# A change to a kernel

A Trainium2 kernel in raw Bass. Each change is traced through the code before it is run; then its result is given, and at the end why.

## The inputs

From the reference program:

~~~python
kernel_name = 'mk_macaron_d1_jaxref_r8_2928b3'
~~~

The reference program's inputs, by name, type and shape:

~~~text
L0_attn_hidden_states: float32 [8, 256, 128]
L0_attn_Wq: float32 [128, 128]
L0_attn_Wk: float32 [128, 128]
L0_attn_Wv: float32 [128, 128]
L0_attn_conv_q: float32 [128, 4]
L0_attn_conv_k: float32 [128, 4]
L0_attn_conv_v: float32 [128, 4]
L0_attn_Wb: float32 [128, 4]
L0_attn_fir_s: float32 [128, 3]
L0_attn_fir_m: float32 [128, 15]
L0_attn_fir_l: float32 [128, 64]
L0_attn_gW1: float32 [2688, 256]
L0_attn_gb1: float32 [256]
L0_attn_gW2: float32 [256, 20]
L0_attn_gb2: float32 [20]
L0_attn_log_tau: float32 [4]
L0_attn_eps_logit: float32 [4, 5]
L0_attn_norm_w: float32 [32]
L0_attn_Wo: float32 [128, 128]
L0_ffn_w1_w: float32 [512, 128]
L0_ffn_w1_s: float32 [512]
L0_ffn_w2_w: float32 [512, 128]
L0_ffn_w2_s: float32 [512]
L0_ffn_h1_w: float32 [512, 512]
L0_ffn_h1_s: float32 [512]
L0_ffn_h2_w: float32 [512, 512]
L0_ffn_h2_s: float32 [512]
L0_ffn_w3_w: float32 [128, 512]
L0_ffn_w3_s: float32 [128]
~~~

## The kernel

This version passes the check below. Parts that the changes do not touch are left out, as marked.

~~~python
from contextlib import ExitStack
import concourse.bass as bass
from concourse import mybir
ALU = mybir.AluOpType
ACT = mybir.ActivationFunctionType
AX_X = mybir.AxisListType.X
F32 = mybir.dt.float32
F32R = mybir.dt.float32r
B, L, D, H, P = 8, 256, 128, 4, 5
DH = D // H
HID = 512
KT = HID // 128
TILE = 512
NT = B * L // TILE
NCH = L // DH
TAPS = 4
PAD = 4
HIST, WIN = 64, 96
LN_EPS, L2_EPS, RMS_EPS = 1e-5, 1e-6, 1e-5
NRING = 4
def ffn_steps(f):
    s = []
    for a in range(0, NT, 2):
        b = a + 1
        if a == 0:
            s += [("in", f, 0), ("in", f, 1)] if f == 0 else []
            s += [("mean", f, 0), ("mean", f, 1), ("var", f, 0), ("var", f, 1)]
        more = a + 2 < NT
        s += [("up", f, a), ("up", f, b)]
        if more and f == 0:
            s += [("in", f, a + 2), ("in", f, b + 2)]
        if more:
            s += [("mean", f, a + 2), ("mean", f, b + 2)]
        s += [("hid1", f, a), ("hid1", f, b)]
        if more:
            s += [("var", f, a + 2), ("var", f, b + 2)]
        s += [("hid2", f, a), ("hid2", f, b), ("down", f, a), ("down", f, b)]
        if f == 1:
            s += [("out", f, a), ("out", f, b)]
    return s
def att_steps():
    s = [("mean", 2, 0), ("mean", 2, 1), ("var", 2, 0), ("var", 2, 1)]
    for t in range(NT):
        s.append(("qkv", 2, t))
        if t + 2 < NT:
            s += [("mean", 2, t + 2), ("var", 2, t + 2)]
        if t:
            s.append(("sumsq", 2, t - 1))
    s.append(("sumsq", 2, NT - 1))
    s += [("vpath", 2, 0)]
    s += [("window", 2, i) for i in range(16)]
    s += [("token", 2, i) for i in range(12)]
    s += [("gram", 2, g) for g in range(2)]
    s += [("inverse", 2, 0)]
    s += [("fir", 2, i) for i in range(16)]
    s += [("chain", 2, n) for n in range(NCH)]
    s += [("stats", 2, 0)]
    for t in range(NT):
        s += [("gate", 2, t), ("logit", 2, t)]
    s += [("mix", 2, 0)]
    s += [("wo", 2, t) for t in range(NT)]
    return s
STEPS = ffn_steps(0) + att_steps() + ffn_steps(1)
RING_A = {"in": 1, "up": KT, "hid1": KT, "hid2": KT, "out": 1, "qkv": 4, "fir": 1, "gate": 2}
RING_D = {"mean": 1, "var": 1, "up": KT, "down": 1, "sumsq": 2, "gram": H, "logit": 1, "wo": 1}
def ring_of(step):
    kind, _, i = step
    if kind in ("window", "token"):
        return (1, 0) if i % 2 == 0 else (0, 1)
    return RING_A.get(kind, 0), RING_D.get(kind, 0)
def before(kinds, weight=lambda s: 1):
    out, n = {}, 0
    for s in STEPS:
        out[s] = n
        if s[0] in kinds:
            n += weight(s)
    return out, n
ANY = {s[0] for s in STEPS}
A_AT, A_ALL = before(ANY, lambda s: ring_of(s)[0])
D_AT, D_ALL = before(ANY, lambda s: ring_of(s)[1])
LAYERS = ("up", "hid1", "hid2")
SET_AT, _ = before(LAYERS)
USED_AT, _ = before(("hid1", "hid2", "down"))
USERS = [s for s in STEPS if s[0] in ("hid1", "hid2", "down")]
NORM_AT, _ = before(("mean",))
VAR_AT, _ = before(("var",))
STAT_ORDER = (4, 0, 1, 2, 3)
V = dict(s1=0, s2=4, g1=8, g2=12, s3=16, norm=17, ltau=18, gb2=19, gb1=20, epsl=22, share=27,
         atau=28, etau=29, eeps=30, lntau=35, s3h=36, itau=37, eps=38, rest=43, l2eps=44, lneps=45, rmseps=46,
         mtau=47, epsd=48)
NVEC = 28
ARENA = 38800
AO = dict(tinv=0, lmat=2048, tmp=4096, vt=5632, kq=13824, ktok=17920, vtok=19968,
          alt=22016, vpad=22016, paths=26112, kn=26112, vb=28160, ln=30208, kbtok=32256, ny=35328, u=37376,
          block=0, sq=4096, ssb=6144, st=8192, ot=10240, uexp=12288, wt=13312,
          stt=0, hid=2048, lg=4096, pl=6144, mix=0, o=2048, oc=8192, small=12288)
def program(nc, d, out):
    ctx = ExitStack()
    with ctx:
        def sb(name, shape, dt=F32, c=ctx):
            return c.enter_context(nc.sbuf_tensor(name, shape, dt))
        def sem(name):
            return ctx.enter_context(nc.semaphore(name))
        ps_a = [ctx.enter_context(nc.psum_tensor(f"ps_a{i}", [128, 512], F32)) for i in range(NRING)]
        ps_d = ctx.enter_context(nc.psum_tensor("ps_d", [128, NRING, 512], F32))
        x_t = sb("x_t", [128, B * L])
        ident = sb("ident", [128, 128])
        mean_w = sb("mean_w", [128, 128])
        head_w = sb("head_w", [128, 128])
        mask = sb("mask", [128, 2, DH])
        gate_x = sb("gate_x", [128, 2, 2 * D], F32R)
        gate_s = sb("gate_s", [128, 2 * D])
        gate_2 = sb("gate_2", [128, 2, 128])
        wo_w = sb("wo_w", [128, D])
        vec = sb("vec", [128, 56])
        toep = sb("toep", [128, 2, H, 8, WIN])
        c1 = ExitStack()
        w_f = [sb("w_f0", [128, 5632], F32R, c1)]
        conv_w = sb("conv_w", [128, 2, 13, 128], F32R, c1)
# ... lines 120 to 125 left out
        arena = sb("arena", [128, ARENA], F32, c2)
# ... lines 127 to 136 left out
        def at(name, *shape):
            n = 1
            for s in shape:
                n *= s
            v = arena[:, AO[name]:AO[name] + n]
            if len(shape) == 1:
                return v
            names = "abcdef"[:len(shape)]
            return v.rearrange(f"p ({' '.join(names)}) -> p {' '.join(names)}", **dict(zip(names, shape)))
        def ln_bufs(f):
            v = at("ln", 10, TILE) if f == 2 else fwork[f][:, 0:5120].rearrange("p (a b) -> p a b", a=10)
            return {k: v[:, 2 * i:2 * i + 2, :] for i, k in enumerate(("xc", "sq", "y", "t3", "u"))}
# ... lines 149 to 151 left out
        kq = at("kq", 2, 16, 128)
        kn = at("kn", 16, 128)
        vb = at("vb", 16, 128)
        vpad = at("vpad", B, HIST + L)
        vt = at("vt", 128, 2, 32)
        ktok = at("ktok", 16, 128)
        vtok = at("vtok", 16, 128)
        alt = at("alt", 2, H, NCH, 2, DH)
        lmat = at("lmat", 2, DH, DH)
        tinv = at("tinv", 2, DH, DH)
        tmp = at("tmp", 1024)
        block = at("block", 2, 8, 2, 128)
        paths = [at("paths", P, 64, DH)[:, p] for p in range(P)]
        kbtok = at("kbtok", 16, 128)
# ... lines 166 to 171 left out
        st = at("st", 64, 32)
# ... lines 173 to 187 left out
        S = {n: sem(n) for n in names}
# ... lines 189 to 198 left out
        ny = at("ny", 4, TILE)
        pall = at("paths", P, 64, DH)
        def vc(name, i=0, n=1):
            return vec[:, V[name] + i:V[name] + i + n]
        def tile(ap, t):
            return ap[:, t * TILE:(t + 1) * TILE]
        def chunked(ap, t):
            g, o = t // 2, 64 * (t % 2)
            return ap[:, NCH * g:NCH * g + NCH, o:o + 64].rearrange("p n (b t) -> p b n t", b=2)
        def plain(ap):
            return ap.rearrange("p (b n t) -> p b n t", b=2, n=NCH)
        def x_ready(e, f, t):
            if f == 0:
                e.wait_ge(S["act_a"], A_AT[("in", 0, t)] + 1)
            elif f == 2:
                e.wait_ge(S["dve_d"], D_AT[("down", 0, t)] + 1)
            else:
                e.wait_ge(S["dve_d"], D_AT[("wo", 2, t)] + 1)
        def part_entry(e, f):
            if f == 2:
                e.wait_ge(S["dve_d"], D_AT[("down", 0, NT - 1)] + 1)
                e.wait_ge(S["gate_sum"], 1)
                e.wait_ge(S["conv_round"], 1)
            if f == 1:
                e.wait_ge(S["dve_d"], D_AT[("wo", 2, NT - 1)] + 1)
        def set_free(e, j):
            if j >= 3:
                user = USERS[j - 3]
                if user[0] == "down":
                    e.wait_ge(S["pe_d"], D_AT[user] + 1)
                else:
                    e.wait_ge(S["pe_a"], A_AT[user] + KT)
        ENTRY = {("mean", 2, 0): 2, ("mean", 1, 0): 1}
        def load_weights(e, stage, first, rest):
            e.dma_start(stage[:, 0:512], d["w1"]).then_inc(first, 16)
            e.dma_start(stage[:, 512:1024], d["w2"]).then_inc(first, 16)
            for k, o in (("h1", 1024), ("h2", 3072)):
                e.dma_start(stage[:, o:o + 2048].rearrange("p (k n) -> p k n", k=KT),
                            d[k].rearrange("(k p) n -> p k n", p=128)).then_inc(rest, 16)
            e.dma_start(stage[:, 5120:5632].rearrange("p (k n) -> p k n", k=KT),
                        d["w3"].rearrange("(k p) n -> p k n", p=128)).then_inc(rest, 16)
        def load_toep(e, grp):
            for h in range(H):
                src = d["fir"][h * DH + 8 * grp:h * DH + 8 * grp + 8, :]
                rows = bass.AP(src.tensor, src.offset, [[3, WIN], [384, 8], [1, WIN]])
                e.dma_start(toep[0:WIN, grp % 2, h], rows).then_inc(S[f"ld_t{grp % 2}"], 16)
        blk = ctx.enter_context(nc.Block())
        @blk.sync
        def _(e):
# ... lines 248 to 261 left out
            for grp in (2, 3):
                e.wait_ge(S["pe_a"], A_AT[("fir", 2, 4 * (grp - 2) + 3)] + 1)
                load_toep(e, grp)
            e.wait_ge(S["act_o"], 2 * NCH)
            load_weights(e, wstage, S["ld_w2"], S["ld_w2"])
            for t in range(NT):
                e.wait_ge(S["act_a"], A_AT[("out", 1, t)] + 1)
                e.dma_start(out_dram[t], iobuf[1][:, t]).then_inc(S["st_out"], 16)
            e.wait_ge(S["st_out"], 16 * NT)
        @blk.gpsimd
        def _(e):
            step = [0]
            def own(ins):
                step[0] += 1
                ins.then_inc(S["pool_step"], 1)
                e.wait_ge(S["pool_step"], step[0])
# ... lines 278 to 294 left out
            e.memset(vec[:, 54:55], 0.0).then_inc(S["mask_done"], 1)
            e.wait_ge(S["ld_gate"], 16 * H * P)
            g = gtmp[:, :].rearrange("p (c n) -> p c n", c=DH)
            w = DH // 2
            while w:
                for h in range(H):
                    r = slice(32 * h, 32 * h + 4 * P)
                    dst = g[r, 0:w] if w > 1 else gate_s[r, :].rearrange("p (a n) -> p a n", a=1)
                    own(e.tensor_tensor(dst, g[r, 0:w], g[r, w:2 * w], ALU.add))
                w //= 2
            e.wait_ge(S["ld_vec"], 16)
            e.tensor_tensor(gate_s[:, :], gate_s[:, :], vc("share").to_broadcast([128, 2 * D]), ALU.mult
                            ).then_inc(S["gate_sum"], 1)
            part_entry(e, 2)
            own(e.memset(xnp[:, 0, :, 0:PAD].bitcast(F32), 0.0))
            own(e.memset(xnp[:, 1, :, 0:PAD].bitcast(F32), 0.0))
            own(e.memset(vpad[:, :, 0:HIST], 0.0))
            e.memset(vec[:, 54:55], 0.0).then_inc(S["pad_zero"], 1)
            e.wait_ge(S["dve_nrm"], NT)
            own(e.memset(tinv, 0.0))
            e.memset(at("tinv", 2, DH * DH)[:, :, 0:DH * DH:DH + 1], 1.0).then_inc(S["eye_done"], 1)
            e.wait_ge(S["inv_done"], 1)
            e.memset(at("block", 4096), 0.0).then_inc(S["block_zero"], 1)
            e.wait_ge(S["act_a"], A_AT[("fir", 2, 15)] + 1)
            e.memset(at("st", 2048), 0.0).then_inc(S["st_zero"], 1)
            e.wait_ge(S["ld_w2"], 16 * 5)
            e.tensor_copy(w_f[1][:, :], wstage[:, :]).then_inc(S["w2_round"], 1)
        @blk.scalar
        def _(e):
            step = [0]
            def own(ins):
                step[0] += 1
                ins.then_inc(S["act_step"], 1)
            def settle():
                e.wait_ge(S["act_step"], step[0])
            e.dma_start(vec[:, 0:NVEC], d["vec"]).then_inc(S["ld_vec"], 16)
            e.dma_start(proj, d["proj"].rearrange("p (i n) -> p i n", i=4)).then_inc(S["ld_proj"], 16)
            e.dma_start(taps, d["taps"].to_broadcast([128, 1536])).then_inc(S["ld_proj"], 16)
            e.dma_start(gx_s, d["gW1"][0:D, :]).then_inc(S["ld_proj"], 16)
            for a in range(2, NT):
                e.dma_start(iobuf[0][:, a], x_dram[a]).then_inc(S["ld_x2"], 16)
            e.dma_start(gate_2[:, :, :], d["gW2"].rearrange("(k p) n -> p k n", p=128)).then_inc(S["ld_late"], 16)
            e.dma_start(wo_w[:, :], d["Wo"]).then_inc(S["ld_late"], 16)
            e.wait_ge(S["ld_vec"], 16)
            own(e.activation(vc("atau"), vc("ltau"), ACT.Abs))
# ... lines 340 to 344 left out
            def blocks(n):
                if n >= 2:
                    e.wait_ge(S["pe_o"], 2 * (n - 1))
                for q in range(4):
                    r = slice(32 * q, 32 * q + 32)
                    e.activation(block[r, n % 2, :, :, r], alt[r, :, :, n].rearrange("p g h a t -> p (g h) a t"),
                                 ACT.Copy).then_inc(S["act_block"], 1)
            def plain_u(n, g):
                e.wait_ge(S["dve_u"], 2 * n + g + 1)
                if n:
                    e.wait_ge(S["pe_o"], 2 * (n - 1) + g + 1)
                e.activation(u_sb[:, g], ps_a[g][:, 0:128], ACT.Copy).then_inc(S["act_u"], 1)
            def output(n, g):
                e.wait_ge(S["pe_o"], 2 * n + g + 1)
                dst = o_t[:, :].rearrange("p (b t) -> p b t", b=B)[:, 4 * g:4 * g + 4, DH * n:DH * n + DH]
                e.activation(dst, ps_a[2 + g][:, 0:128].rearrange("p (b t) -> p b t", b=4), ACT.Copy
                             ).then_inc(S["act_o"], 1)
            def squares(q):
                if q >= 2:
                    e.wait_ge(S["dve_stat"], q - 1)
                p, half = STAT_ORDER[q // 2], q % 2
                e.activation(sq_p[:, half], paths[p][:, 32 * half:32 * half + 32], ACT.Square
                             ).then_inc(S["act_stat"], 1)
            for s in STEPS:
# ... lines 369 to 373 left out
                if kind == "in":
                    e.wait_ge(S["pe_a"], a + 1)
                    e.activation(tile(x_t, i), bank[:, :], ACT.Copy).then_inc(S["act_a"], 1)
                elif kind == "mean":
                    n = NORM_AT[s]
                    if n >= 2:
                        e.wait_ge(S["dve_xn"], n - 1)
                    e.wait_ge(S["dve_d"], dd + 1)
                    e.activation(lnb[f]["sq"][:, i % 2], lnb[f]["xc"][:, i % 2], ACT.Square).then_inc(S["act_sq"], 1)
                elif kind == "var":
                    e.wait_ge(S["pe_d"], dd + 1)
                    own(e.activation(lnb[f]["y"][:, i % 2], ps_d[:, dd % NRING], ACT.Abs_reciprocal_sqrt,
                                     bias=vc("lneps")))
                    settle()
                    e.activation(lnb[f]["sq"][:, i % 2], lnb[f]["y"][:, i % 2], ACT.Square).then_inc(S["act_t"], 1)
                elif kind == "up":
                    for m in range(KT):
                        gi = KT * SET_AT[s] + m
                        e.wait_ge(S["pe_a"], a + m + 1)
                        if gi >= 4:
                            e.wait_ge(S["dve_lo"], gi - 3)
                        e.activation(gbuf[f][:, gi % 4], ps_a[(a + m) % NRING][:, :], ACT.Silu,
                                     scale=vc("s1", m)).then_inc(S["act_a"], 1)
                elif kind in ("hid1", "hid2"):
                    j = SET_AT[s]
                    set_free(e, j)
                    for m in range(KT):
                        gi = KT * j + m
                        sc = vc("g1" if kind == "hid1" else "g2", m)
                        e.wait_ge(S["pe_a"], a + m + 1)
                        e.wait_ge(S["dve_lo"], gi - 3)
                        src = ps_a[(a + m) % NRING]
                        e.activation(gbuf[f][:, gi % 4], src[:, :], ACT.Gelu, scale=sc).then_inc(S["act_step"], 1)
                        step[0] += 1
                        e.activation(acts[f][:, j % 3, 0, m], src[:, :], ACT.Gelu, scale=sc).then_inc(S["act_a"], 1)
                elif kind == "qkv":
                    k2 = i % 2
                    if i >= 2:
                        e.wait_ge(S["dve_nrm"], i - 1)
                    else:
                        e.wait_ge(S["pad_zero"], 1)
                    for w in range(4):
                        e.wait_ge(S["pe_a"], a + w + 1)
                        src = ps_a[(a + w) % NRING][:, :]
                        if w == 2:
                            e.activation(vpad[:, 2 * i:2 * i + 2, HIST:HIST + L],
                                         src.rearrange("p (b t) -> p b t", b=2), ACT.Silu).then_inc(S["act_a"], 1)
                        elif w == 3:
                            e.activation(qs[:, 4 + k2], src, ACT.Tanh, scale=0.5).then_inc(S["act_a"], 1)
                        else:
                            e.activation(qs[:, 2 * w + k2], src, ACT.Silu).then_inc(S["act_a"], 1)
                    e.wait_ge(S["act_a"], a + 2)
                    for w in range(2):
                        e.activation(qs[:, 6 + 2 * w + k2], qs[:, 2 * w + k2], ACT.Square).then_inc(S["act_ss"], 1)
                elif kind == "sumsq":
                    for w in range(2):
                        y = ny[:, 2 * w + i % 2]
                        e.wait_ge(S["pe_d"], dd + w + 1)
                        own(e.activation(y, ps_d[:, (dd + w) % NRING], ACT.Abs_reciprocal_sqrt, bias=vc("l2eps")))
                        settle()
                        e.activation(qs[:, 6 + 2 * w + i % 2], y, ACT.Square).then_inc(S["act_nt"], 1)
                elif kind in ("window", "token") and ring_of(s)[0]:
                    e.wait_ge(S["pe_a"], a + 1)
                    if kind == "window":
                        half, b = i // 8, i % 8
                        e.activation(vt[0:WIN, :, half, 4 * b:4 * b + 4].rearrange("p c w -> p w c"),
                                     bank[0:WIN, :].rearrange("p (w c) -> p w c", w=4), ACT.Copy
                                     ).then_inc(S["act_a"], 1)
                    else:
                        dst = (ktok, vtok, kbtok)[i // 4][:, 4 * (i % 4):4 * (i % 4) + 4, :]
                        e.activation(dst, bank[:, :].rearrange("p (g c) -> p g c", g=4), ACT.Copy
                                     ).then_inc(S["act_a"], 1)
                elif kind == "fir":
                    e.wait_ge(S["pe_a"], a + 1)
                    dst = pall[:, 0:3, :, 2 * i:2 * i + 2][:, :, ::-1, :].rearrange("p f t c -> p c t f")
                    e.activation(dst, bank[:, 0:384].rearrange("p (c x f) -> p c x f", c=2, x=64), ACT.Copy
                                 ).then_inc(S["act_a"], 1)
                elif kind == "chain":
                    n = i
                    if n == 0:
                        e.wait_ge(S["block_zero"], 1)
                        blocks(0)
                    plain_u(n, 0)
                    if n + 1 < NCH:
                        blocks(n + 1)
                    if n:
                        output(n - 1, 1)
                    plain_u(n, 1)
                    output(n, 0)
                    if n + 1 < NCH:
                        for g in range(2):
                            e.wait_ge(S["pe_w"], 2 * n + g + 1)
                            if n >= 2:
                                e.wait_ge(S["pe_p"], 2 * (n - 1) + g + 1)
                            e.activation(w_t[:, (n + 1) % 2, g], ps_d[:, 2 + g, 0:128], ACT.Copy, scale=-1.0
                                         ).then_inc(S["act_w"], 1)
                    else:
                        output(n, 1)
                    squares(n)
                elif kind == "stats":
                    e.wait_ge(S["path3"], 1)
                    squares(NCH)
                    squares(NCH + 1)
                    e.wait_ge(S["dve_stat"], 2 * P)
                    e.activation(st[:, :, 3:4 * P:4], st[:, :, 1:4 * P:4], ACT.Sqrt).then_inc(S["act_norm"], 1)
                elif kind == "gate":
                    if i >= 2:
                        e.wait_ge(S["pe_d"], D_AT[("logit", 2, i - 2)] + 1)
                    for m in range(2):
                        e.wait_ge(S["pe_a"], a + m + 1)
                        e.activation(hid[:, i % 2, m], ps_a[(a + m) % NRING][:, :], ACT.Gelu,
                                     bias=vc("gb1", m)).then_inc(S["act_a"], 1)
                elif kind == "mix":
                    e.wait_ge(S["dve_sub"], 1)
# ... lines 488 to 492 left out
                elif kind == "out":
                    e.wait_ge(S["pe_a"], a + 1)
                    e.activation(iobuf[1][:, i], bank[:, :].rearrange("p (j c) -> p j c", j=4), ACT.Copy
                                 ).then_inc(S["act_a"], 1)
        @blk.tensor
        def _(e):
            state = dict(chain_over=False)
            def take_a(n):
                if state["chain_over"]:
                    state["chain_over"] = False
                    e.wait_ge(S["act_o"], 2 * NCH)
                    e.wait_ge(S["dve_s"], 2 * (NCH - 1))
                    e.wait_ge(S["act_w"], 2 * (NCH - 1))
                if n >= NRING:
                    e.wait_ge(S["act_a"], n - NRING + 1)
                return ps_a[n % NRING]
            def take_d(n):
                if n >= NRING:
                    e.wait_ge(S["dve_d"], n - NRING + 1)
                return ps_d[:, n % NRING]
            def start_u(n, g):
                e.wait_ge(S["act_block"], 4 * (n + 1))
                if n:
                    e.wait_ge(S["act_u"], 2 * (n - 1) + g + 1)
                for h in range(H):
                    c = slice(32 * h, 32 * h + 32)
                    last = e.matmul(ps_a[g][:, c], block[:, n % 2, 4 * g + h, 0, :], vtok[:, NCH * g + n, c],
                                    start=h == 0, stop=not n, skip_group_check=True)
                if not n:
                    last.then_inc(S["pe_p"], 1)
            def finish_u(n, g):
                e.wait_ge(S["dve_s"], 2 * (n - 1) + g + 1)
                e.wait_ge(S["act_w"], 2 * (n - 1) + g + 1)
                for b in range(4):
                    c = slice(32 * b, 32 * b + 32)
                    last = e.matmul(ps_a[g][c, 0:128], w_t[:, n % 2, g, c], s_sb[:, (n - 1) % 2, 4 * g + b, :],
                                    start=False, stop=True, skip_group_check=True)
                last.then_inc(S["pe_p"], 1)
            def next_s(n, g):
                e.wait_ge(S["dve_u"], 2 * n + g + 1)
                e.matmul(ps_d[:, g, :].rearrange("p (b c) -> p b c", b=4), ktok[:, NCH * g + n, :], u_exp[:, g],
                         start=n == 0, stop=True, skip_group_check=True).then_inc(S["pe_s"], 1)
            def output(n, g):
# ... lines 536 to 542 left out
                if n:
                    for b in range(4):
                        c = slice(32 * b, 32 * b + 32)
                        last = e.matmul(ps_a[2 + g][:, c], s_sb[:, (n - 1) % 2, 4 * g + b, :],
                                        kq[:, 1, NCH * g + n, c], start=False, stop=True, skip_group_check=True)
                last.then_inc(S["pe_o"], 1)
            e.wait_ge(S["consts"], 1)
            for s in STEPS:
                kind, f, i = s
                a, dd = A_AT[s], D_AT[s]
                if kind == "in":
                    e.wait_ge(S["ld_x" if i < 2 else "ld_x2"], 32)
                    bank = take_a(a)
                    for j in range(4):
                        last = e.transpose(bank[:, 128 * j:128 * j + 128], iobuf[0][:, i, j, :], ident[:, :])
                    last.then_inc(S["pe_a"], 1)
                elif kind == "mean":
                    x_ready(e, f, i)
                    e.matmul(take_d(dd), mean_w[:, :], tile(x_t, i), start=True, stop=True).then_inc(S["pe_d"], 1)
                elif kind == "var":
                    e.wait_ge(S["act_sq"], NORM_AT[("mean", f, i)] + 1)
                    e.matmul(take_d(dd), mean_w[:, :], lnb[f]["sq"][:, i % 2], start=True, stop=True
                             ).then_inc(S["pe_d"], 1)
                elif kind == "up":
                    if i == 0:
                        e.wait_ge(S["up_round" if f == 0 else "w2_round"], 1)
                    e.wait_ge(S["dve_xn"], VAR_AT[("var", f, i)] + 1)
                    for m in range(KT):
                        for bank, o, done in ((take_a(a + m)[:, :], 0, "pe_a"), (take_d(dd + m), 512, "pe_d")):
                            for part in range(2):
                                last = e.matmul(bank, w_f[f][:, o + 128 * m:o + 128 * m + 128],
                                                xn_f[f][:, i % 2, part], start=part == 0, stop=part == 1)
                            last.then_inc(S[done], 1)
                elif kind in ("hid1", "hid2"):
                    if kind == "hid1" and i == 0 and f == 0:
# ... lines 578 to 580 left out
                    for m in range(KT):
                        bank = take_a(a + m)
                        for k in range(KT):
                            if m == 0:
                                e.wait_ge(S["dve_lo"], KT * c + k + 1)
                            for part in range(2):
                                last = e.matmul(bank[:, :], w_f[f][:, o + 512 * k + 128 * m:o + 512 * k + 128 * m + 128],
                                                acts[f][:, c % 3, part, k], start=k == 0 and part == 0,
                                                stop=k == KT - 1 and part == 1)
                        last.then_inc(S["pe_a"], 1)
                elif kind == "down":
                    c = USED_AT[s]
                    bank = take_d(dd)
                    for k in range(KT):
                        e.wait_ge(S["dve_lo"], KT * c + k + 1)
                        for part in range(2):
                            last = e.matmul(bank, w_f[f][:, 5120 + 128 * k:5120 + 128 * k + 128],
                                            acts[f][:, c % 3, part, k], start=k == 0 and part == 0,
                                            stop=k == KT - 1 and part == 1)
                    last.then_inc(S["pe_d"], 1)
                elif kind == "qkv":
                    if i == 0:
                        e.wait_ge(S["pad_zero"], 1)
                    e.wait_ge(S["dve_xn"], VAR_AT[("var", 2, i)] + 1)
                    for w in range(4):
                        bank = take_a(a + w)[:, :].rearrange("p (b t) -> p b t", b=2)
                        todo = [(w * TAPS + j, 1 + j) for j in range(TAPS)] if w < 3 else [(12, PAD)]
                        todo = [(ww, o, hw, hx) for ww, o in todo for hw, hx in ((0, 0), (0, 1), (1, 0))]
                        for n, (ww, o, hw, hx) in enumerate(todo):
                            last = e.matmul(bank, conv_w[:, hw, ww], xnp[:, hx, 2 * i:2 * i + 2, o:o + L],
                                            start=n == 0, stop=n == len(todo) - 1)
                        last.then_inc(S["pe_a"], 1)
                elif kind == "sumsq":
                    for w in range(2):
                        e.wait_ge(S["act_ss"], 2 * i + w + 1)
                        e.matmul(take_d(dd + w), head_w[:, :], qs[:, 6 + 2 * w + i % 2], start=True, stop=True
                                 ).then_inc(S["pe_d"], 1)
                elif kind in ("window", "token"):
                    if i == 0:
                        e.wait_ge(S["dve_nrm"], NT)
                    on_a = ring_of(s)[0]
                    bank = take_a(a) if on_a else take_d(dd)
                    for w in range(4):
                        if kind == "window":
                            o = DH * (2 * w + i // 8)
                            last = e.transpose(bank[0:WIN, 128 * w:128 * w + 128], vpad[:, i % 8, o:o + WIN], ident[:, :])
                        else:
                            src = (kn, vb, kq[:, 0])[i // 4][:, 4 * (i % 4) + w, :]
                            last = e.transpose(bank[:, 128 * w:128 * w + 128], src, ident[:, :])
                    last.then_inc(S["pe_a" if on_a else "pe_d"], 1)
                elif kind == "gram":
                    banks = [take_d(dd + h) for h in range(H)]
                    for n in range(NCH):
                        for b in range(4):
                            c = slice(32 * b, 32 * b + 32)
                            for h in range(H):
                                r = slice(32 * h, 32 * h + 32)
                                last = e.matmul(banks[h][c, 64 * n:64 * n + 64].rearrange("p (a t) -> p a t", a=2),
                                                kn[r, NCH * i + n, c], kq[r, :, NCH * i + n, c],
                                                start=True, stop=True)
                                if n == NCH - 1 and b == 3:
                                    last.then_inc(S["pe_d"], 1)
                elif kind == "fir":
                    grp = i // 4
                    if i == 0:
                        e.wait_ge(S["act_a"], A_AT[("token", 2, 11)])
                        e.wait_ge(S["dve_d"], D_AT[("gram", 2, 0)])
                    if i % 4 == 0:
                        e.wait_ge(S[f"ld_t{grp % 2}"], 64 * (grp // 2 + 1))
                    bank = take_a(a)
                    for c2 in range(2):
                        for half in range(2):
                            for h in range(H):
                                dl = (2 * i + c2) % 8
                                o = 192 * c2 + WIN * (1 - half)
                                last = e.matmul(bank[32 * h:32 * h + 32, o:o + WIN],
                                                vt[0:WIN, DH * h + 2 * i + c2, half, :], toep[0:WIN, grp % 2, h, dl],
                                                start=True, stop=True)
                    last.then_inc(S["pe_a"], 1)
                elif kind == "chain":
                    n = i
                    if n == 0:
                        e.wait_ge(S["act_a"], a)
                        e.wait_ge(S["dve_d"], dd)
                        start_u(0, 0)
                        start_u(0, 1)
                    else:
                        finish_u(n, 0)
# ... lines 669 to 674 left out
                    if n < NCH - 1:
                        next_s(n, 1)
                        for g in range(2):
# ... lines 678 to 680 left out
                            for h in range(H):
                                c = slice(32 * h, 32 * h + 32)
                                last = e.matmul(ps_d[c, 2 + g, 0:128], kbtok[:, NCH * g + n + 1, c],
                                                block[:, (n + 1) % 2, 4 * g + h, 0, :], start=True, stop=True)
                            last.then_inc(S["pe_w"], 1)
                        start_u(n + 1, 0)
                        start_u(n + 1, 1)
# ... lines 688 to 690 left out
                elif kind == "gate":
                    if i == 0:
                        e.wait_ge(S["st_turned"], 1)
                    for m in range(2):
                        c = slice(128 * m, 128 * m + 128)
                        bank = take_a(a + m)[:, :]
                        for n, (hw, hx) in enumerate(((0, 0), (0, 1), (1, 0))):
                            e.matmul(bank.rearrange("p (b t) -> p b t", b=2), gate_x[:, hw, c],
                                     xnp[:, hx, 2 * i:2 * i + 2, PAD:PAD + L], start=n == 0, stop=False)
                        e.matmul(bank, gate_s[:, c], tile(st_t, i), start=False, stop=True).then_inc(S["pe_a"], 1)
                elif kind == "logit":
                    bank = take_d(dd)
                    if i == 0:
                        e.wait_ge(S["ld_late"], 32)
                    for m in range(2):
                        e.wait_ge(S["act_a"], A_AT[("gate", 2, i)] + m + 1)
                        last = e.matmul(bank, gate_2[:, m, :], hid[:, i % 2, m], start=m == 0, stop=m == 1)
                    last.then_inc(S["pe_d"], 1)
                elif kind == "wo":
                    if i == 0:
                        e.wait_ge(S["o_turned"], 1)
                    e.matmul(take_d(dd), wo_w[:, :], tile(o_c, i), start=True, stop=True).then_inc(S["pe_d"], 1)
                elif kind == "out":
                    e.wait_ge(S["dve_d"], D_AT[("down", 1, i)] + 1)
                    bank = take_a(a)
                    for j in range(4):
                        last = e.transpose(bank[:, 128 * j:128 * j + 128], x_t[:, i * TILE + 128 * j:i * TILE + 128 * j + 128],
                                           ident[:, :])
                    last.then_inc(S["pe_a"], 1)
        @blk.vector
        def _(e):
            step = [0]
            def own(ins):
                step[0] += 1
                ins.then_inc(S["dve_step"], 1)
            def settle():
                e.wait_ge(S["dve_step"], step[0])
# ... lines 728 to 756 left out
            def refine(bank, t, y, src, eps, free):
                e.scalar_tensor_tensor(out=t, in0=bank, scalar=eps, in1=t, op0=ALU.add, op1=ALU.mult
                                       ).then_inc(S["dve_d"], 1)
                own(e.tensor_tensor(src, src, y, ALU.mult))
                free()
                own(e.tensor_scalar(t, t, -0.5, 1.5, ALU.mult, ALU.add))
                settle()
            def spread_u(n, g):
                e.wait_ge(S["pe_p"], 2 * n + g + 1)
                e.tensor_tensor(u_exp[:, g], ps_a[g][:, 0:128].unsqueeze(1).to_broadcast([128, 4, 128]),
                                head_w[:, 0:128:32].unsqueeze(2).to_broadcast([128, 4, 128]), ALU.mult
                                ).then_inc(S["dve_u"], 1)
            def mask_s(n, g):
                e.wait_ge(S["pe_s"], 2 * n + g + 1)
                if n:
                    e.wait_ge(S["pe_o"], 2 * (n - 1) + g + 1)
                e.tensor_tensor(s_sb[:, n % 2, 4 * g:4 * g + 4, :], ps_d[:, g, :].rearrange("p (b c) -> p b c", b=4),
                                head_w[:, :].unsqueeze(1).to_broadcast([128, 4, 128]), ALU.mult
                                ).then_inc(S["dve_s"], 1)
            def sums(q):
                p, r = STAT_ORDER[q // 2], slice(32 * (q % 2), 32 * (q % 2) + 32)
                own(e.tensor_reduce(st[:, r, 4 * p], paths[p][:, r], AX_X, ALU.add))
            def absolute_sums(q):
                p, r = STAT_ORDER[q // 2], slice(32 * (q % 2), 32 * (q % 2) + 32)
                own(e.tensor_reduce(st[:, r, 4 * p + 2], paths[p][:, r], AX_X, ALU.add, apply_absolute_value=True))
            def square_sums(q):
                p, r = STAT_ORDER[q // 2], slice(32 * (q % 2), 32 * (q % 2) + 32)
                e.wait_ge(S["act_stat"], q + 1)
                e.tensor_reduce(st[:, r, 4 * p + 1], sq_p[:, q % 2], AX_X, ALU.add).then_inc(S["dve_stat"], 1)
            for s in STEPS:
                kind, f, i = s
# ... lines 788 to 790 left out
                if kind == "mean":
                    e.wait_ge(S["pe_d"], dd + 1)
                    x_ready(e, f, i)
                    if NORM_AT[s] >= 2:
                        e.wait_ge(S["act_t"], NORM_AT[s] - 1)
                    e.tensor_tensor(lnb[f]["xc"][:, i % 2], tile(x_t, i), ps_d[:, dd % NRING], ALU.subtract
                                    ).then_inc(S["dve_d"], 1)
                elif kind == "var":
                    b = {k: v[:, i % 2] for k, v in lnb[f].items()}
                    e.wait_ge(S["act_t"], VAR_AT[s] + 1)
                    refine(ps_d[:, dd % NRING], b["sq"], b["y"], b["xc"], LN_EPS,
                           lambda: e.wait_ge(S["dve_d"], dd + 1))
                    own(e.tensor_tensor(b["u"], b["xc"], b["sq"], ALU.mult))
                    settle()
# ... lines 805 to 807 left out
                    else:
                        if i >= 2:
                            e.wait_ge(S["pe_d"], D_AT[("up", f, i - 2)] + KT)
                        hi, lo, u = xn_f[f][:, i % 2, 0], xn_f[f][:, i % 2, 1], b["u"]
                    own(e.tensor_copy(hi, u))
# ... lines 813 to 817 left out
                elif kind == "up":
                    j = SET_AT[s]
                    set_free(e, j)
                    for m in range(KT):
                        e.wait_ge(S["pe_d"], dd + m + 1)
                        e.wait_ge(S["act_a"], a + m + 1)
                        e.scalar_tensor_tensor(out=hbuf[f][:, m % 2], in0=ps_d[:, (dd + m) % NRING], scalar=vc("s2", m),
                                               in1=gbuf[f][:, (KT * j + m) % 4], op0=ALU.mult, op1=ALU.mult
                                               ).then_inc(S["dve_d"], 1)
                        e.wait_ge(S["dve_d"], dd + m + 1)
                        own(e.tensor_copy(acts[f][:, j % 3, 0, m], hbuf[f][:, m % 2]))
                        settle()
# ... lines 830 to 836 left out
                elif kind in ("hid1", "hid2"):
                    j = SET_AT[s]
                    for m in range(KT):
                        e.wait_ge(S["act_a"], a + m + 1)
                        e.tensor_tensor(acts[f][:, j % 3, 1, m], gbuf[f][:, (KT * j + m) % 4],
                                        acts[f][:, j % 3, 0, m].bitcast(F32), ALU.subtract).then_inc(S["dve_lo"], 1)
                    if s == ("hid1", 0, 1):
                        projections()
                elif kind == "down":
                    e.wait_ge(S["pe_d"], dd + 1)
                    e.scalar_tensor_tensor(out=tile(x_t, i), in0=ps_d[:, dd % NRING], scalar=vc("s3h"), in1=tile(x_t, i),
                                           op0=ALU.mult, op1=ALU.add).then_inc(S["dve_d"], 1)
                elif kind == "sumsq":
                    k2 = i % 2
                    e.wait_ge(S["act_a"], A_AT[("qkv", 2, i)] + 4)
                    own(e.tensor_scalar(qs[:, 4 + k2], qs[:, 4 + k2], 0.5, 0.5, ALU.mult, ALU.add))
                    settle()
                    beta = qs[:, 4 + k2].rearrange("p (b t) -> p b t", b=2)
                    own(e.tensor_tensor(chunked(vb, i),
                                        vpad[:, 2 * i:2 * i + 2, HIST:HIST + L].rearrange("p b (n t) -> p b n t", n=NCH),
                                        plain(qs[:, 4 + k2]), ALU.mult))
                    for w in range(2):
                        src, t, y = qs[:, 2 * w + k2], qs[:, 6 + 2 * w + k2], ny[:, 2 * w + k2]
                        e.wait_ge(S["act_nt"], 2 * i + w + 1)
                        refine(ps_d[:, (dd + w) % NRING], t, y, src, L2_EPS,
                               lambda: e.wait_ge(S["dve_d"], dd + w + 1))
                        own(e.tensor_tensor(chunked(kq[:, 1] if w == 0 else kn, i), plain(src), plain(t), ALU.mult))
                    settle()
                    e.tensor_tensor(chunked(kq[:, 0], i), chunked(kn, i), plain(qs[:, 4 + k2]), ALU.mult
                                    ).then_inc(S["dve_nrm"], 1)
                elif kind == "vpath":
                    e.wait_ge(S["dve_nrm"], NT)
                    own(e.transpose(paths[4].rearrange("p t c -> p (t c)"),
                                    vpad[:, :, HIST:HIST + L].rearrange("p b (w t) -> p t b w", t=64)))
                elif kind in ("window", "token") and ring_of(s)[1]:
                    e.wait_ge(S["pe_d"], dd + 1)
                    bank = ps_d[:, dd % NRING]
                    if kind == "window":
                        half, b = i // 8, i % 8
                        e.tensor_copy(vt[0:WIN, :, half, 4 * b:4 * b + 4].rearrange("p c w -> p w c"),
                                      bank[0:WIN, :].rearrange("p (w c) -> p w c", w=4)).then_inc(S["dve_d"], 1)
                    else:
                        dst = (ktok, vtok, kbtok)[i // 4][:, 4 * (i % 4):4 * (i % 4) + 4, :]
                        e.tensor_copy(dst, bank.rearrange("p (g c) -> p g c", g=4)).then_inc(S["dve_d"], 1)
                elif kind == "gram":
                    if i == 0:
                        settle()
                    mk = mask[:, :, :].rearrange("p a t -> p (a t)").unsqueeze(1).to_broadcast([128, NCH, 64])
                    for h in range(H):
                        e.wait_ge(S["pe_d"], dd + h + 1)
                        e.tensor_tensor(alt[:, i, h].rearrange("p n a t -> p n (a t)"),
                                        ps_d[:, (dd + h) % NRING].rearrange("p (n x) -> p n x", n=NCH), mk, ALU.mult
                                        ).then_inc(S["dve_d"], 1)
                elif kind == "inverse":
                    e.wait_ge(S["dve_d"], dd)
                    e.wait_ge(S["eye_done"], 1)
                    at_a = alt[:, :, :, :, 0, :].rearrange("p g h n t -> p g t (h n)")
                    own(e.transpose(lmat.rearrange("p g i j -> p (g i j)"), at_a))
                    settle()
                    for j in range(DH - 1):
                        k = DH - 1 - j
                        sub = tinv[:, :, j + 1:DH, 0:j + 1]
                        prod = tmp[:, 0:2 * k * (j + 1)].rearrange("p (g i c) -> p g i c", g=2, i=k)
                        own(e.tensor_tensor(prod, lmat[:, :, j + 1:DH, j:j + 1].to_broadcast([128, 2, k, j + 1]),
                                            tinv[:, :, j:j + 1, 0:j + 1].to_broadcast([128, 2, k, j + 1]), ALU.mult))
                        settle()
                        own(e.tensor_tensor(sub, sub, prod, ALU.subtract))
                        settle()
                    e.transpose(at_a, tinv.rearrange("p g i j -> p (g i j)")).then_inc(S["inv_done"], 1)
                elif kind == "chain":
                    n = i
# ... lines 908 to 918 left out
                elif kind == "stats":
# ... lines 920 to 929 left out
                    e.transpose(st_t[:, :].rearrange("p (x t) -> p t x", t=64),
                                st.rearrange("p t c -> p (t c)")).then_inc(S["st_turned"], 1)
                elif kind == "logit":
                    e.wait_ge(S["pe_d"], dd + 1)
                    e.tensor_scalar(tile(lg, i), ps_d[:, dd % NRING], vc("gb2"), vc("itau"), ALU.add, ALU.mult
                                    ).then_inc(S["dve_d"], 1)
                elif kind == "mix":
                    e.wait_ge(S["dve_d"], dd)
                    own(e.transpose(pl.rearrange("p t c -> p (t c)"), lg[:, :].rearrange("p (x t) -> p t x", t=64)))
                    settle()
# ... lines 940 to 943 left out
                    def per_token(v):
                        return v.unsqueeze(2).to_broadcast([128, 64, P])
# ... lines 946 to 992 left out
                    e.tensor_tensor(tile(x_t, i), tile(x_t, i), ps_d[:, dd % NRING], ALU.add).then_inc(S["dve_d"], 1)
_OUT = (B * L, D)
def lay_out(x):
    import numpy as np
    def cols(name):
        return np.asarray(x[name]).reshape(-1, 128).T
    a = {k: np.asarray(v) for k, v in x.items()}
    fir = np.zeros((D, 128, 3), np.float32)
# ... lines 1001 to 1007 left out
    vec = [cols("L0_ffn_w1_s"), cols("L0_ffn_w2_s"), cols("L0_ffn_h1_s"), cols("L0_ffn_h2_s"), cols("L0_ffn_w3_s"),
           np.tile(a["L0_attn_norm_w"], H)[:, None], np.repeat(a["L0_attn_log_tau"], DH)[:, None],
           gb2.reshape(128, 1), cols("L0_attn_gb1"), np.repeat(a["L0_attn_eps_logit"], DH, axis=0),
           np.tile(np.array([1 / DH, 1 / DH, 1 / DH, 1], np.float32), 32)[:, None]]
# ... lines 1012 to 1021 left out
def kernel(**inputs):
    import concourse.bacc as bacc
    from concourse.bass_utils import run_bass_kernel_spmd
    nc = bacc.Bacc("TRN2", target_bir_lowering=False, num_devices=1)
    arrays = lay_out(inputs)
    d = {k: nc.dram_tensor("in_" + k, v.shape, mybir.dt.from_np(v.dtype), kind="ExternalInput").ap() for k, v in arrays.items()}
    out = nc.dram_tensor("y", _OUT, F32, kind="ExternalOutput").ap()
    program(nc, d, out)
    r = run_bass_kernel_spmd(nc, [{"in_" + k: v for k, v in arrays.items()}], core_ids=[0])
    return r.results[0]["y"].reshape(B, L, D)
~~~

## The check

Each version is built for the chip and then run in the instruction-level simulator with its race detector on. The run must end, and the outputs must be finite and agree with the reference within bounds. A version can fail by a data race, a semaphore race, a deadlock, NaN or inf, wrong values, a read of memory that it has not written, or a refusal by the build. The simulator fills memory that was never written with NaN and refuses most reads of bytes that still belong to an earlier tile.

## Change 1, to the kernel above

~~~diff
--- before.py
+++ after.py
@@ -48,10 +48,10 @@
             s.append(("sumsq", 2, t - 1))
     s.append(("sumsq", 2, NT - 1))
     s += [("vpath", 2, 0)]
+    s += [("gram", 2, g) for g in range(2)]
+    s += [("inverse", 2, 0)]
     s += [("window", 2, i) for i in range(16)]
     s += [("token", 2, i) for i in range(12)]
-    s += [("gram", 2, g) for g in range(2)]
-    s += [("inverse", 2, 0)]
     s += [("fir", 2, i) for i in range(16)]
     s += [("chain", 2, n) for n in range(NCH)]
     s += [("stats", 2, 0)]
@@ -61,12 +61,10 @@
     s += [("wo", 2, t) for t in range(NT)]
     return s
 STEPS = ffn_steps(0) + att_steps() + ffn_steps(1)
-RING_A = {"in": 1, "up": KT, "hid1": KT, "hid2": KT, "out": 1, "qkv": 4, "fir": 1, "gate": 2}
+RING_A = {"in": 1, "up": KT, "hid1": KT, "hid2": KT, "out": 1, "qkv": 4, "window": 1, "token": 1, "fir": 1, "gate": 2}
 RING_D = {"mean": 1, "var": 1, "up": KT, "down": 1, "sumsq": 2, "gram": H, "logit": 1, "wo": 1}
 def ring_of(step):
     kind, _, i = step
-    if kind in ("window", "token"):
-        return (1, 0) if i % 2 == 0 else (0, 1)
     return RING_A.get(kind, 0), RING_D.get(kind, 0)
 def before(kinds, weight=lambda s: 1):
     out, n = {}, 0
@@ -89,10 +87,10 @@
          atau=28, etau=29, eeps=30, lntau=35, s3h=36, itau=37, eps=38, rest=43, l2eps=44, lneps=45, rmseps=46,
          mtau=47, epsd=48)
 NVEC = 28
-ARENA = 38800
-AO = dict(tinv=0, lmat=2048, tmp=4096, vt=5632, kq=13824, ktok=17920, vtok=19968,
-          alt=22016, vpad=22016, paths=26112, kn=26112, vb=28160, ln=30208, kbtok=32256, ny=35328, u=37376,
-          block=0, sq=4096, ssb=6144, st=8192, ot=10240, uexp=12288, wt=13312,
+ARENA = 38912
+AO = dict(tinv=0, lmat=2048, tmp=4096, vt=5632, ny=5632, kq=13824, ktok=17920, vtok=19968,
+          alt=22016, paths=26112, kn=26112, vb=28160, ln=30208, kbtok=32256, vpad=36352,
+          uexp=0, wt=1024, ssb=1536, sq=3584, st=5632, ot=7680, block=9728, u=36352,
           stt=0, hid=2048, lg=4096, pl=6144, mix=0, o=2048, oc=8192, small=12288)
 def program(nc, d, out):
     ctx = ExitStack()
@@ -313,9 +311,8 @@
             e.wait_ge(S["dve_nrm"], NT)
             own(e.memset(tinv, 0.0))
             e.memset(at("tinv", 2, DH * DH)[:, :, 0:DH * DH:DH + 1], 1.0).then_inc(S["eye_done"], 1)
-            e.wait_ge(S["inv_done"], 1)
+            e.wait_ge(S["pe_a"], A_AT[("fir", 2, 15)] + 1)
             e.memset(at("block", 4096), 0.0).then_inc(S["block_zero"], 1)
-            e.wait_ge(S["act_a"], A_AT[("fir", 2, 15)] + 1)
             e.memset(at("st", 2048), 0.0).then_inc(S["st_zero"], 1)
             e.wait_ge(S["ld_w2"], 16 * 5)
             e.tensor_copy(w_f[1][:, :], wstage[:, :]).then_inc(S["w2_round"], 1)
@@ -432,7 +429,7 @@
                         own(e.activation(y, ps_d[:, (dd + w) % NRING], ACT.Abs_reciprocal_sqrt, bias=vc("l2eps")))
                         settle()
                         e.activation(qs[:, 6 + 2 * w + i % 2], y, ACT.Square).then_inc(S["act_nt"], 1)
-                elif kind in ("window", "token") and ring_of(s)[0]:
+                elif kind in ("window", "token"):
                     e.wait_ge(S["pe_a"], a + 1)
                     if kind == "window":
                         half, b = i // 8, i % 8
@@ -452,6 +449,7 @@
                     n = i
                     if n == 0:
                         e.wait_ge(S["block_zero"], 1)
+                        e.wait_ge(S["inv_done"], 1)
                         blocks(0)
                     plain_u(n, 0)
                     if n + 1 < NCH:
@@ -616,10 +614,7 @@
                         e.matmul(take_d(dd + w), head_w[:, :], qs[:, 6 + 2 * w + i % 2], start=True, stop=True
                                  ).then_inc(S["pe_d"], 1)
                 elif kind in ("window", "token"):
-                    if i == 0:
-                        e.wait_ge(S["dve_nrm"], NT)
-                    on_a = ring_of(s)[0]
-                    bank = take_a(a) if on_a else take_d(dd)
+                    bank = take_a(a)
                     for w in range(4):
                         if kind == "window":
                             o = DH * (2 * w + i // 8)
@@ -627,8 +622,10 @@
                         else:
                             src = (kn, vb, kq[:, 0])[i // 4][:, 4 * (i % 4) + w, :]
                             last = e.transpose(bank[:, 128 * w:128 * w + 128], src, ident[:, :])
-                    last.then_inc(S["pe_a" if on_a else "pe_d"], 1)
+                    last.then_inc(S["pe_a"], 1)
                 elif kind == "gram":
+                    if i == 0:
+                        e.wait_ge(S["dve_nrm"], NT)
                     banks = [take_d(dd + h) for h in range(H)]
                     for n in range(NCH):
                         for b in range(4):
@@ -644,7 +641,6 @@
                     grp = i // 4
                     if i == 0:
                         e.wait_ge(S["act_a"], A_AT[("token", 2, 11)])
-                        e.wait_ge(S["dve_d"], D_AT[("gram", 2, 0)])
                     if i % 4 == 0:
                         e.wait_ge(S[f"ld_t{grp % 2}"], 64 * (grp // 2 + 1))
                     bank = take_a(a)
@@ -868,16 +864,6 @@
                     e.wait_ge(S["dve_nrm"], NT)
                     own(e.transpose(paths[4].rearrange("p t c -> p (t c)"),
                                     vpad[:, :, HIST:HIST + L].rearrange("p b (w t) -> p t b w", t=64)))
-                elif kind in ("window", "token") and ring_of(s)[1]:
-                    e.wait_ge(S["pe_d"], dd + 1)
-                    bank = ps_d[:, dd % NRING]
-                    if kind == "window":
-                        half, b = i // 8, i % 8
-                        e.tensor_copy(vt[0:WIN, :, half, 4 * b:4 * b + 4].rearrange("p c w -> p w c"),
-                                      bank[0:WIN, :].rearrange("p (w c) -> p w c", w=4)).then_inc(S["dve_d"], 1)
-                    else:
-                        dst = (ktok, vtok, kbtok)[i // 4][:, 4 * (i % 4):4 * (i % 4) + 4, :]
-                        e.tensor_copy(dst, bank.rearrange("p (g c) -> p g c", g=4)).then_inc(S["dve_d"], 1)
                 elif kind == "gram":
                     if i == 0:
                         settle()
~~~

### Trace

1. The diff, in order.
   - `att_steps`: gram and inverse move ahead of window and token.
   - `RING_A`/`ring_of`: all 28 window and token steps now use the A ring.
   - `ARENA`/`AO`: 38912 words. ny, vpad, uexp, wt, ssb, sq, st, ot, block and u move.
   - Pool: the block memset waits on `pe_a` of fir 15. The `inv_done` wait and the `act_a` wait go.
   - Scalar: window and token evacuation is unconditional; chain 0 gains an `inv_done` wait.
   - Tensor: the `dve_nrm` wait moves to gram 0; fir 0 loses its `dve_d` wait.
   - Vector: the window/token evacuation is removed.

2. Ring counts. `A_AT` and `D_AT` are rebuilt from `STEPS`, so producers and consumers use the same numbers. Window and token add 28 to A; the 14 D entries vanish. Each PE bank comes from `take_a(a)`, with `act_a >= n-3`. Scalar increments once per step in the same order. Gram 0 takes four D banks after sumsq 3; gram 1 waits for the four gram 0 evacuations. Inverse waits `dve_d >= dd`, which counts all eight gram evacuations. The counts agree.

3. Layout in words:
   - tinv 0-2048, lmat 2048-4096, tmp 4096-5120, vt 5632-13824, ny 5632-7680
   - kq 13824-17920, ktok to 19968, vtok to 22016, alt 22016-26112
   - paths 26112-36352 (kn = paths[0], vb = paths[1], kbtok = paths[3])
   - vpad 36352 + 8*320 = 38912, exactly the end
   - chain: uexp 0-1024, wt 1024-1536, ssb 1536-3584, sq 3584-5632, st 5632-7680, ot 7680-9728, block 9728-13824

   The arena grows by 112 words, or 448 bytes per partition. Several allocations are left out, so no total can be formed.

4. Does gram writing alt early destroy vpad, which windows still read? The old vpad sat at 22016, on alt. The new one ends the arena and meets neither alt nor paths. paths[4] is 34304-36352, so vpath stops where vpad starts.

5. Are the windows' inputs ready with their own `dve_nrm` wait gone? PE now passes `e.wait_ge(S["dve_nrm"], NT)` in gram 0, earlier in its own stream. The last `dve_nrm` follows Vector's wait on `act_a` for qkv 3's four evacuations and the `settle()` for vb and kn. vpad's zero columns were covered by PE's `pad_zero` wait in qkv 0. All window and token sources are complete.

6. ny on vt: Scalar writes ny and Vector reads it in sumsq. The first vt write is window 0, after `pe_a`, which lies behind gram 0's `dve_nrm >= 4`. Those two lifetimes cannot meet. During qkv, ny also shares 5632-7680 with whatever the omitted lines place there. `qs` has no entry in `AO`, and `conv_w` is in context c1, whose closing and address are left out. Printed tensors alone, with c1 and the arena both open, come to 39392 + 35840 + 155648 = 230880 bytes. The Trainium skill's SBUF page gives 224 KiB active, 229376, so c1 memory must be reused somehow. Whether `conv_w` lies under ny cannot be read from the printed lines. sumsq 0 precedes qkv 2, so such an overlap would matter. It stays an open risk.

7. Fir 0 waits `act_a >= A_AT[("token",2,11)]`, which excludes token 11. Is that short? Fir reads vt, written by windows 0-15, all counted. Token 11 writes kbtok[12:16], first read in chain. Chain 0 has `e.wait_ge(S["act_a"], a)`, covering token 11 and all firs. Fir evacuations write paths[0..2] over kn and vb. PE's reads of those precede fir in PE order, and Scalar waits `pe_a`. kbtok, on paths[3], is untouched by them.

8. Pool's block memset now covers 9728-13824, inside vt. Its wait is `pe_a >= A_AT[("fir",2,15)] + 1`. The PSUM page of the Trainium skill states that matmuls complete in program order, so every vt read is over. st at 5632-7680 is also inside vt and shares this wait. No memset behind the dropped wait touches tinv any more, so dropping Pool's `inv_done` wait costs nothing there. Scalar reads the inverted alt in `blocks(0)`, and there the new `e.wait_ge(S["inv_done"], 1)` stands before it.

9. st_zero formerly implied the fir evacuations were done. Does Vector lose that before summing paths[0..2]? PE's chain 0 waits `act_a >= a`, and `pe_p` comes from matmuls after it, so `spread_u`'s wait carries the same fact. The sums' exact placement in Vector's chain code is left out. `STAT_ORDER` begins with path 4, which Vector wrote itself, settled at gram 0.

10. Chain buffers on the inverse's: `u_exp` is written after `pe_p`, behind `act_block`, behind `inv_done`. `w_t` and `sq_p` are written by Scalar after `inv_done`. The inverse's final transpose follows `settle()`, so lmat and tmp reads have ended. `s_sb` 1536-3584 is written after `pe_s`, on the same chain. `o_t` 7680-9728 lies in dead vt and is written after `pe_o`. `u_sb` starts at 36352, on vpad. Window reads are before chain on PE, and vpath's read was settled before gram 0.

11. Later stages. `st_t` at 0-2048 covers uexp, wt and part of ssb; the omitted stats code must follow the last chain output, and `squares(NCH)` waits on `path3`. `hid` 2048-4096 is written only after gate matmuls, behind `st_turned`. `lg` 4096-6144 overlaps st's first 512 words; logits also follow `st_turned`, signalled by the transpose that reads st. `pl` 6144-8192 overlaps ot's first 512 words. Its write is in mix. The omitted code appears to consume `o_t` into path 3 before that, which is not printed.

12. Deadlock? DVE inverse needs `eye_done`, which Pool signals after `dve_nrm` alone. Pool then blocks on fir 15; PE reaches it needing no inverse. Chain 0 then needs `block_zero` and `inv_done`, both reachable. `load_toep` waits on earlier fir counts. No cycle appears.

13. PSUM: windows, tokens and firs use ps_a between PE and Scalar under ring waits, while gram uses ps_d. Chain takes all eight banks after `act_a >= a` and `dve_d >= dd`. Its end is closed by the `chain_over` waits in the gate's `take_a`. Operands of the moved evacuation are the forms Scalar already ran on even steps.

14. Weighing: no printed line gives a failure. The riskiest new access is ny at 5632 during qkv. Its meeting with vt is closed by gram 0's `dve_nrm` wait, but its neighbours `qs` and `conv_w` are unseen. If it fails, an unordered overlap there is the likeliest form. The forecast is a pass.

Verdict before the run: it passes the check (chance of passing: 69 in 100).

### Result

The version failed with a data race.

~~~text
RaceCondition: Single-core race (core 0)
WRITE(arena) without proper synchronization with prior op READ(conv_w) which is PE instruction #466, but this WRITE is only synchronized with PE instructions through #463.
Prior Instruction I-1709 :  PE Matmult out=[dt.float32@ps_a0_set:[[512, 128], [1, 512]]] in=[dt.float32r@xnp_set+3121:[[4160, 128], [260, 2], [1, 256]], dt.float32r@conv_w_set:[[3328, 128], [1, 128]]] start_tensor_calc=False stop_tensor_calc=False tile_size=(128, 128) tile_position=(0, 0) 
Current Instruction I-505 : ACT Activation wait:S[pe_d]>=37 out=[dt.float32@arena_set+5632:[[38912, 128], [1, 512]]] in=[dt.float32@ps_d_set:[[2048, 128], [1, 512]], dt.float32@vec_set+44:[[56, 128], [1, 1]], 1, 0] func=ActivationFunctionType.Abs_reciprocal_sqrt  update:S[act_step]++1
~~~

## Trying a fix

Step 6 left this open. ACT I-505 writes `ny[:, 0]` at word 5632 in sumsq 0; PE #466, I-1709, reads `conv_w` in qkv 2, and the ACT write covers only #463. `ny` needs words idle during qkv: 22016, the original `vpad`, before `alt` is written.

~~~diff
--- before.py
+++ after.py
@@ -89,5 +89,5 @@
 NVEC = 28
 ARENA = 38912
-AO = dict(tinv=0, lmat=2048, tmp=4096, vt=5632, ny=5632, kq=13824, ktok=17920, vtok=19968,
+AO = dict(tinv=0, lmat=2048, tmp=4096, vt=5632, ny=22016, kq=13824, ktok=17920, vtok=19968,
           alt=22016, paths=26112, kn=26112, vb=28160, ln=30208, kbtok=32256, vpad=36352,
           uexp=0, wt=1024, ssb=1536, sq=3584, st=5632, ot=7680, block=9728, u=36352,
~~~

`ny` takes 22016-24064, which the passing version wrote as `vpad` throughout qkv, so no `conv_w` bytes lie there. `alt` is first written in gram 0, after Vector's eight `act_nt` waits and `settle()`. The arena total does not change. The remaining risk is a second overlap in chain or mix, where `st`, `ot` and `sq` moved beside unseen code. A pass is more likely than not. Chance of passing: 77 in 100.

The patched version passed the check.

The run confirms the new place for `ny`, and nothing was run on a chip. The patch cures the fault: sumsq now writes words that the passing kernel used for `vpad` during qkv, so it leaves the weights alone. It adds no wait and gives up only the place that the change chose for `ny`. `ny` now shares words with `alt`, safe while Vector's sumsq comes before its gram. The run does not test other places for `ny`.

## Why change 1 failed

Live bytes may not be overwritten; the rule comes from code and message. The passing kernel had `ny=35328`, away from the weights, and its `vt=5632` was written only in the windows, after every qkv. For `ny` only the address kept the weights safe. For `vt` the order did: each write of it waits for a transpose that PE issues after the last qkv. A chip would be harmed (not run): qkv 2 and 3 still need weights that Scalar overwrites with reciprocal roots.

The trace in hindsight. The forecast was wrong. Step 6 reached the exact place and left it: "Whether `conv_w` lies under ny cannot be read from the printed lines." It had already shown that `c1` and the arena could not both fit separately, and that "sumsq 0 precedes qkv 2".

The missing sum was of printed sizes. `w_f = [sb("w_f0", [128, 5632], F32R, c1)]` is followed at once by `conv_w`, and its 5632 words equal the new `ny=5632`. With 2*13*128 = 3328 words, `conv_w` likely fills arena words 5632 to 8960, if the arena begins where `c1` began. That was enough to forecast a failure.

Step 14 rightly closed ny's meeting with vt by gram 0's `dve_nrm` wait, and rightly named an unordered overlap with `qs` or `conv_w` as the likeliest failure. Its fault was to forecast a pass with that overlap unchecked. The patched version moves ny alone and passes, so the other moves in the layout were not what failed the check.

To carry over. When a change moves a buffer inside an arena that reuses freed tensors, add up the sizes of those tensors in allocation order. Order the buffer's first write after the last use, read or write, of each old tensor under it, and do not compare it only with the arena's own names.
